# A change to a kernel

A Trainium2 kernel in raw Bass. Each change is traced through the code before it is run; then its result is given, and at the end why.

## The inputs

From the reference program:

~~~python
kernel_name = 'mk_xattn_ffn_d4_seqx_r4_1aedd6'
~~~

The reference program's inputs, by name, type and shape:

~~~text
x: float32 [4, 512, 256]
ctx_512: float32 [4, 512, 128]
L0_xattn_Wk: float32 [256, 256]
L0_xattn_bk: float32 [256]
L0_xattn_Wq: float32 [256, 256]
L0_xattn_bq: float32 [256]
L0_xattn_Wv: float32 [256, 256]
L0_xattn_bv: float32 [256]
L0_xattn_Wck: float32 [128, 256]
L0_xattn_bck: float32 [256]
L0_xattn_Wcq: float32 [256, 256]
L0_xattn_bcq: float32 [256]
L0_xattn_Wcv: float32 [128, 256]
L0_xattn_bcv: float32 [256]
L0_xattn_Wp: float32 [256, 256]
L0_xattn_bp: float32 [256]
L0_ffn_W1: float32 [1024, 256]
L0_ffn_b1: float32 [1024]
L0_ffn_W2: float32 [256, 1024]
L0_ffn_b2: float32 [256]
L1_xattn_Wq: float32 [256, 256]
L1_xattn_bq: float32 [256]
L1_xattn_Wk: float32 [128, 256]
L1_xattn_bk: float32 [256]
L1_xattn_Wv: float32 [128, 256]
L1_xattn_bv: float32 [256]
L1_xattn_Wo: float32 [256, 256]
L1_xattn_bo: float32 [256]
L1_ffn_W1: float32 [1024, 256]
L1_ffn_b1: float32 [1024]
L1_ffn_W2: float32 [256, 1024]
L1_ffn_b2: float32 [256]
L1_ffn_scale: float32 []
L2_xattn_ln1_g: float32 [256]
L2_xattn_ln1_b: float32 [256]
L2_xattn_ln2_g: float32 [256]
L2_xattn_ln2_b: float32 [256]
L2_xattn_a1_wq: float32 [16, 256, 32]
L2_xattn_a1_wk: float32 [16, 256, 32]
L2_xattn_a1_wv: float32 [16, 256, 32]
L2_xattn_a1_li1_w: float32 [512, 256]
L2_xattn_a1_li1_b: float32 [256]
L2_xattn_a1_lnx_g: float32 [256]
L2_xattn_a1_lnx_b: float32 [256]
L2_xattn_a1_lny_g: float32 [256]
L2_xattn_a1_lny_b: float32 [256]
L2_xattn_a1_ln3_g: float32 [256]
L2_xattn_a1_ln3_b: float32 [256]
L2_xattn_a1_li2_w: float32 [256, 1024]
L2_xattn_a1_li2_b: float32 [1024]
L2_xattn_a1_li3_w: float32 [1024, 256]
L2_xattn_a1_li3_b: float32 [256]
L2_xattn_a2_wq: float32 [16, 256, 32]
L2_xattn_a2_wk: float32 [16, 128, 32]
L2_xattn_a2_wv: float32 [16, 128, 32]
L2_xattn_a2_li1_w: float32 [512, 256]
L2_xattn_a2_li1_b: float32 [256]
L2_xattn_a2_lnx_g: float32 [256]
L2_xattn_a2_lnx_b: float32 [256]
L2_xattn_a2_lny_g: float32 [128]
L2_xattn_a2_lny_b: float32 [128]
L2_xattn_a2_ln3_g: float32 [256]
L2_xattn_a2_ln3_b: float32 [256]
L2_xattn_a2_li2_w: float32 [256, 1024]
L2_xattn_a2_li2_b: float32 [1024]
L2_xattn_a2_li3_w: float32 [1024, 256]
L2_xattn_a2_li3_b: float32 [256]
L2_ffn_w1_w: float32 [1024, 256]
L2_ffn_w1_s: float32 [1024]
L2_ffn_w2_w: float32 [1024, 256]
L2_ffn_w2_s: float32 [1024]
L2_ffn_h1_w: float32 [1024, 1024]
L2_ffn_h1_s: float32 [1024]
L2_ffn_h2_w: float32 [1024, 1024]
L2_ffn_h2_s: float32 [1024]
L2_ffn_w3_w: float32 [256, 1024]
L2_ffn_w3_s: float32 [256]
L3_xattn_Wq: float32 [256, 256]
L3_xattn_Wkv: float32 [512, 128]
L3_xattn_Wo: float32 [256, 256]
L3_ffn_gate_w: float32 [1024, 256]
L3_ffn_up_w: float32 [1024, 256]
L3_ffn_down_w: float32 [256, 1024]
L3_ffn_s_in: float32 [1]
L3_ffn_s_in_down: float32 [1]
~~~

## The kernel

This version passes the check below. Parts that the changes do not touch are left out, as marked.

~~~python
from collections import namedtuple
from contextlib import ExitStack
import numpy as np
import concourse.bass as bass
from concourse import mybir
P = 128
B, S, C, CC = 4, 512, 256, 128
HEADS = 16
NT = B * S // P
TB = S // P
KC = C // P
FF = 4 * C
KF = FF // P
# ... lines 14 to 26 left out
        self.sem, self.step, self.value = ctx.enter_context(nc.semaphore(name)), step, 0
    def due(self):
        self.value += self.step
        return Event(self, self.value)
# ... lines 31 to 34 left out
    def wait_ge(self, *events):
        for event in events:
            if event is not None and self.seen.get(event.by, 0) < event.value:
                self.seen[event.by] = event.value
                self.engine.wait_ge(event.by.sem, event.value)
class Banks:
    def __init__(self, aps):
        self.aps, self.free, self.n = aps, [None] * len(aps), 0
    def take(self):
        i = self.n % len(self.aps)
        self.n += 1
        return i, self.aps[i]
# ... lines 47 to 49 left out
Stats = namedtuple("Stats", "tiles t0 t1 ready var root done")
# ... lines 51 to 53 left out
Turn = namedtuple("Turn", "tiles ident bank after mm evac dst dst_low affine temp evac_after mid done")
# ... lines 55 to 67 left out
RowsOut = namedtuple("RowsOut", "at un bank dst after copied spill landing spill_read")
# ... lines 69 to 74 left out
UnitIn = namedtuple("UnitIn", "at un back raw_dram rec_dram after landing")
Divide = namedtuple("Divide", "at un back ot first after done")
ProjectOut = namedtuple("ProjectOut", "ot n t bank after mm weight")
Residual = namedtuple("Residual", "bank dst src after done")
# ... lines 79 to 85 stand in the diff
PickEven = namedtuple("PickEven", "pick lora pair bank after mm dst copy_after done")
Adapt = namedtuple("Adapt", "s w1 w2 w1e w2e even odd odd_cols scale term after w1_done w2_pool w2_vector")
PickInit = namedtuple("PickInit", "pick done")
SplitBlock = namedtuple("SplitBlock", "raw row high low after row_after copied free done")
# ... lines 90 to 96 stand in the diff
Turn16 = namedtuple("Turn16", "pieces qo bank after mm dst copy_after done")
GateUp = namedtuple("GateUp", "at x gate up bank_g bank_u after_g after_u mm_g mm_u hid alpha_g alpha_u hid_after silu done")
Down = namedtuple("Down", "bank hq Dt after mm alpha t done")
Store = namedtuple("Store", "dst src after landing")
# ... lines 101 to 106 left out
def build_program(nc, dram, out):
    ctx = ExitStack()
    with ctx:
        def sb(scope, name, shape, dt=F32):
            return scope.enter_context(nc.sbuf_tensor(name, shape, dt))
        signals = {}
        def due(name):
            if name not in signals:
                signals[name] = Signal(nc, ctx, name)
            return signals[name].due()
        def sem(event):
            return event.by.sem
# ... lines 119 to 128 left out
        add = plan.append
# ... lines 130 to 132 left out
        def load(dst, src, after=()):
# ... lines 134 to 138 left out
        bank_t = [ctx.enter_context(nc.psum_tensor(f"bank_t{i}", [P, 2, 512], F32)) for i in range(3)]
        bank_o = ctx.enter_context(nc.psum_tensor("bank_o", [P, 512], F32))
        bank_m = ctx.enter_context(nc.psum_tensor("bank_m", [P, 512], F32))
        ALL = Banks([bank_t[i][:, c, :] for i in range(3) for c in range(2)] + [bank_o[:, :], bank_m[:, :]])
        X = sb(ctx, "X", [P, NT, C])
        XT = sb(ctx, "XT", [P, B, KC, S])
        ctxT = sb(ctx, "ctxT", [P, B, S])
        xn = sb(ctx, "xn", [P, 2, TB, C])
# ... lines 147 to 150 left out
        ident = sb(ctx, "ident", [P, P])
# ... lines 152 to 158 left out
        x_in = [load(X[:, TB * b:TB * b + TB, :], dram["x"][b].rearrange("(t p) c -> p t c", p=P)) for b in range(B)]
# ... lines 160 to 173 left out
        def add_rows(dst, row, after, op=ALU.add):
# ... lines 175 to 177 left out
        xn_free = [None, None]
        bias_added = [None] * B
        never = lambda t: None
        def turn(tiles, after, evac, dst, dst_low=None, affine=None, temp=None, evac_after=(), ring=None):
            ring = ALL if ring is None else ring
            i_bank, bank = ring.take()
# ... lines 184 to 192 left out
            add(Turn(tiles, ident, bank, [*after, const_ready, free], mm, evac, dst, dst_low, affine, temp,
# ... lines 194 to 196 left out
        def copy_to(dst):
            def evac(b, k, tiles, after, more=()):
                return turn(tiles, after, "vector" if k % 2 else "scalar", dst(b, k), evac_after=more)
            return evac
        def norm_transposed(tile_of, ready, evac, width=C, gate=None, batches=range(B)):
# ... lines 202 to 204 left out
            for b in batches:
                if b == b0 + 1:
                    e_stats = norm_stats(tile_of, ready, TB * b, TB * b1 + TB)
                e_n = normalise([(xn[:, b % 2, i, 0:width], tile_of(TB * b + i), TB * b + i) for i in range(TB)],
                                [e_first if b == b0 else e_stats, xn_free[b % 2]])
                mine = []
                for k in range(width // P):
                    e_t, e_e = evac(b, k, [xn[:, b % 2, i, k * P:(k + 1) * P] for i in range(TB)], [e_n],
                                    [gate(b, e_n)] if gate else [])
                    mine.append(e_e)
                xn_free[b % 2] = e_t
                events.append(mine)
# ... lines 217 to 259 left out
        def attention(tag, scope, D, jobs, project, st, norm=None):
# ... lines 261 to 296 left out
            tiles = Banks([bank_t[i] for i in range(3)])
# ... lines 298 to 335 left out
            def project_stack(un, which):
# ... lines 337 to 340 left out
                mm, e_f, e_h, e_l = due("stack_projected"), due("stack_full"), due("stack_high"), due("stack_low")
# ... lines 342 to 405 left out
            def turn_max_rows(un, e):
                i_bank, bank = misc.take()
                mm, copied = due("rows_turned"), due("rows_copied")
# ... lines 409 to 503 left out
            def feed(upto, most=2):
                fed = []
                for _ in range(most):
                    if n_max[0] < min(upto, len(flat)):
                        un = flat[n_max[0]][0]
                        if len(un.stacked) == un.n_parts:
                            fed.append(smax(*flat[n_max[0]]))
# ... lines 511 to 523 left out
            if norm is not None:
                chores.append(norm.rest)
# ... lines 526 to 529 left out
            while n_max[0] < unit_ticks:
# ... lines 531 to 535 left out
            for un in units:
# ... lines 537 to 541 left out
                for g in range(n_groups):
                    for place, kt in enumerate(key_tiles(un.job["mode"])):
                        parts = []
                        for p in range(at.GP):
                            fed = feed(at_tick + lead + 1)
                            parts.append(probabilities(un, g * at.GP + p, kt, fed))
                            if len(pending) > lag:
                                pending.pop(0)()
# ... lines 550 to 553 left out
                        pending.append(lambda un=un, g=g, kt=kt, place=place, parts=parts: values(
# ... lines 555 to 557 left out
            while pending:
                pending.pop(0)()
            run_all()
        def project_into(dst, Wo, src=None):
            src = dst if src is None else src
            def project(b, OT, n, ready, ring, OT_free, later):
                def step(t):
                    i_bank, bank = ring.take()
                    mm, done = due("out_projected"), due("residual_added")
                    at = slice(TB * b + t, TB * b + t + 2)
                    add(ProjectOut(OT, n, t, bank, [ring.free[i_bank], *ready], mm, Wo))
                    out = Residual(bank, dst[:, at, :], src[:, at, :], [mm, bias_added[b]], done)
# ... lines 570 to 575 left out
        def load_context():
            ctx_tok = xn[:, :, :, :].rearrange("p s t c -> p (s t c)").rearrange("p (t c) -> p t c", c=CC)
            e_in = load(ctx_tok, dram["ctx_512"].rearrange("b (t p) c -> p (b t) c", p=P), xn_free)
            for b in range(B):
                e_t, e_c = turn([ctx_tok[:, TB * b + i, :] for i in range(TB)], [e_in], "scalar", ctxT[:, b, :])
            xn_free[:] = [e_t, e_t]
# ... lines 582 to 588 left out
        def L0_xattn(scope):
# ... lines 590 to 608 left out
            attention("L0", scope, 16, [
                dict(qsrc=xsrc, ksrc=xsrc, Wq=W["Wq"], Wk=W["Wk"], Wv=W["Wv"], bq=bq[:, 0, :], bk=bq[:, 1, :],
                     bv=rows["bv"], mode="causal"),
                dict(qsrc=xsrc, ksrc=csrc, Wq=W["Wcq"], Wk=Wc["Wck"], Wv=Wc["Wcv"], bq=bq[:, 2, :],
                     bk=bq[:, 3, :], bv=rows["bcv"], mode="full")], project_into(X, Wo), st, norm)
        def norm_x(src=None, evac=None, ready=never, **more):
            src = X if src is None else src
# ... lines 616 to 618 left out
        ALL_TERMS = (("high", "high"), ("high", "low"), ("low", "high"))
        def three_passes(stationary, moving, ks, parts=ALL_TERMS):
            return [(stationary(a, k), moving(b, k)) for k in range(ks) for a, b in parts]
        def split_ffn(scope, tag, src, dst, bias, W1, b1, W2, make_w, affine=None, exact=False):
            e_w = []
            xs = [{w: sb(scope, f"{tag}_x{i}_{w}", [P, KC, S], F32R) for w in ("high", "low")} for i in range(2)]
# ... lines 625 to 631 stand in the diff
                n_t[0] += 1
                return i, t32[i][:, :]
            def norm(b):
                e = norm_stats(lambda t: src[:, t, :], never, TB * b, TB * b + TB)
                e_n = normalise([(xn[:, b % 2, i, :], src[:, TB * b + i, :], TB * b + i) for i in range(TB)],
                                [e, xn_free[b % 2]])
                bias_added[b] = add_rows(dst[:, TB * b:TB * b + TB, :], bias, [e_n])
                return e_n
            def turned(b, e_n):
                events = []
                for k in range(KC):
                    tiles = [xn[:, b % 2, i, k * P:(k + 1) * P] for i in range(TB)]
                    high, low = (xs[b % 2][w][:, k, :] for w in ("high", "low"))
                    if affine is None:
                        xn_free[b % 2], e = turn(tiles, [e_n], "split", high, low, evac_after=[x_free[b % 2]])
                    else:
                        i, t = temporary()
                        g, b_ = affine
                        xn_free[b % 2], e = turn(tiles, [e_n], "affine_split", high, low,
                                                 (g[:, k:k + 1], b_[:, k:k + 1]), t, [x_free[b % 2], t_free[i]])
# ... lines 652 to 660 stand in the diff
                    i, t = temporary()
                    mm, gelu = due("hidden_summed"), due("gelu_done")
                    copier = ("scalar", "vector")[m % 2]
                    if copier == "scalar":
                        due("gelu_done")
                    split = due("hidden_split")
                    add(Hidden3(bank, terms, [ALL.free[i_bank], e_w[0], *e_x], mm, t, [mm, t_free[i]], b1[:, m:m + 1],
                                gelu, copier, h["high"][:, m, :], h["low"][:, m, :], [h_free[b % 2]], split))
                    ALL.free[i_bank] = gelu
# ... lines 670 to 704 stand in the diff
            T1, T2 = sb(scope, "L0f_T1", [P, KC, FF], F32R), sb(scope, "L0f_T2", [P, KF, C], F32R)
            scratch = sb(scope, "L0f_scratch", [P, 2, KC * FF])
            th = sb(scope, "L0f_th", [P, 2, 4])
            loads = [weight_load(W1[:, :, :], "L0_ffn_W1_T", KC), weight_load(W2[:, :, :], "L0_ffn_W2_T", KF),
# ... lines 709 to 711 left out
            def ternary(i, W, T, loaded):
                i_bank, bank = ALL.take()
# ... lines 714 to 719 left out
            split_ffn(scope, "L0f", X, X, b2, {"high": T1}, b1, {"high": T2},
                      [lambda: ternary(0, W1, T1, loads[0]), lambda: ternary(1, W2, T2, loads[1])], exact=True)
        def L1_xattn(scope):
# ... lines 723 to 735 left out
            attention("L1", scope, 16, [dict(
                qsrc=lambda b: (XT[:, b, :, :], KC, xt[b]), ksrc=lambda b: (ctxT[:, b:b + 1, :], 1, []),
                Wq=Wq, Wk=Wk, Wv=Wv, bq=bq[:, 0, :], bk=bq[:, 1, :], bv=bv, mode="full")], project_into(X, Wo), st, norm)
        def L1_ffn(scope):
            W1, W2 = sb(scope, "L1f_W1", [P, KC, FF]), sb(scope, "L1f_W2", [P, KF, C])
            b1, b2 = sb(scope, "L1f_b1", [P, KF]), sb(scope, "L1f_b2", [P, C])
            scale = sb(scope, "L1f_scale", [P, 1])
            W1e = [sb(scope, f"L1f_W1e{i}", [P, KC, FF]) for i in range(2)]
            W2e = [sb(scope, f"L1f_W2e{i}", [P, KF, C]) for i in range(2)]
# ... lines 745 to 749 left out
            hT = [sb(scope, f"L1f_hT{i}", [P, KF, S]) for i in range(2)]
            loads = [weight_load(W1[:, :, :], "L1_ffn_W1_T", KC), weight_load(W2[:, :, :], "L1_ffn_W2_T", KF),
# ... lines 752 to 756 left out
            def gate(b, e_n):
                if b not in keep:
                    keep[b] = due("lora_kept")
                    add(Keep(lora[:, b, :], xn[0:32, b % 2, 0, :], [e_n], keep[b]))
# ... lines 761 to 764 left out
            for b in range(B):
                bias_added[b] = add_rows(X[:, TB * b:TB * b + TB, :], b2, [normal_done])
            def prepare(b):
                s = b % 2
                for pair in range(4):
                    i_bank, bank = ALL.take()
                    mm, done = due("even_picked"), due("even_out")
                    add(PickEven(pick, lora[:, b, :], pair, bank, [e_pick, keep[b], ALL.free[i_bank]], mm,
                                 even[s][:, 2 * pair:2 * pair + 2, :].rearrange("p j c -> p (j c)"),
# ... lines 774 to 777 left out
                s_ = Adapt(s, W1, W2, W1e[s], W2e[s], even[s], odd[s], odd_cols, scale, term,
# ... lines 779 to 784 left out
            for b in range(B):
                if b + 1 < B:
                    weights.append(prepare(b + 1))
                w1, w2, e_w1, e_w2 = weights[b]
                for m in range(KF):
                    i_bank, bank = ALL.take()
                    mm, e_h = due("hidden_summed"), due("gelu_done")
                    add(Hidden(bank, w1, XT[:, b, :, :], KC, m, [ALL.free[i_bank], *xt[b], e_w1], mm, ACT.Gelu,
                               hT[b % 2][:, m, :], b1[:, m:m + 1], [mm, h_free[b % 2]], e_h))
                    ALL.free[i_bank] = e_h
                for t in range(TB):
                    i_bank, bank = ALL.take()
                    mm, done = due("output_summed"), due("output_added")
                    add(Output(bank[:, 0:C], hT[b % 2], w2, t, TB * b + t, [ALL.free[i_bank], e_h, *e_w2], mm, X,
                               [mm, bias_added[b]], done))
# ... lines 800 to 806 left out
        def L2_entry_norms(Y, a):
# ... lines 808 to 811 left out
            if a == "a1":
                e = norm_stats(lambda t: X[:, t, :], never)
                e = normalise([(Y[:, t, :], X[:, t, :], t) for t in range(NT)], [e])
            ready = []
            for b in range(B):
# ... lines 817 to 820 left out
                ready.append(add_rows(v, b_, [e_m]))
            return ready
        def L2_attention(scope, a, Y):
# ... lines 824 to 863 left out
            bias_added[:] = [None] * B
# ... lines 865 to 867 left out
        def L2_feed_forward(scope, a, Y, dst):
            t = f"L2f{a}"
            W1, W2 = sb(scope, f"{t}_W1", [P, KC, FF]), sb(scope, f"{t}_W2", [P, KF, C])
            b1, b2 = sb(scope, f"{t}_b1", [P, KF]), sb(scope, f"{t}_b2", [P, C])
            aff, loads = load_affine(scope, t, [f"{a}_ln3_g", f"{a}_ln3_b"])
            loads += [weight_load(W1[:, :, :], f"L2_xattn_{a}_li2_w", KC), weight_load(W2[:, :, :], f"L2_xattn_{a}_li3_w", KF),
# ... lines 874 to 878 left out
            W1s, W2s = ({w: sb(scope, f"{t}_W{i}_{w}", list(W.shape), F32R) for w in ("high", "low")}
                        for i, W in ((1, W1), (2, W2)))
# ... lines 881 to 886 left out
            split_ffn(scope, t, Z, dst, b2, W1s, b1, W2s, [lambda: split_weight(W1s, W1, loads[2]),
                                                           lambda: split_weight(W2s, W2, loads[3])],
                      affine=(aff[:, 0, :], aff[:, 1, :]))
        def L2_xattn():
            with ExitStack() as outer:
# ... lines 892 to 895 left out
                stage(lambda scope: L2_feed_forward(scope, "a2", Y, X))
        def L2_ffn(scope):
            parts = ("high", "low")
            act = [{w: sb(scope, f"L2g_act{i}_{w}", [P, 2, KF, S], F32R) for w in parts} for i in range(2)]
            xs = {w: act[1][w][:, :, 0:KC, :] for w in parts}
            raw = [sb(scope, f"L2g_raw{i}", [P, KF, P]) for i in range(2)]
            wsplit = [{w: sb(scope, f"L2g_w{i}_{w}", [P, KF, P], F32R) for w in parts} for i in range(2)]
            h32, s3 = [ctxT[:, i, :] for i in range(2)], ctxT[:, 2, 0:C]
            sc = sb(scope, "L2g_scales", [P, 4, KF])
            e_small = [load(sc[:, i, :], dram[f"L2_ffn_{n}_s_cols"]) for i, n in enumerate(("w1", "w2", "h1", "h2"))]
            e_small.append(row_load(s3, "L2_ffn_w3_s"))
            one = ([(n, m, KC) for m in range(KF) for n in ("w1", "w2")]
                   + [(n, m, KF) for n in ("h1", "h2") for m in range(KF)] + [("w3", m, KC) for m in range(KF)])
# ... lines 909 to 932 left out
            def passes(terms, after):
                s = Passes(terms, after, due("block_summed"))
                add(s)
                return s.mm
            def layer(src, ks, e_src, dst, e_free, scale, what):
                for m in range(KF):
                    n, w, e_w = next_block()
                    banks = []
                    for b2 in range(2):
                        i_bank, bank = ALL.take()
                        e_mm = passes([(bank, three_passes(lambda a, k: w[a][:, k, :],
                                                           lambda b, k, b2=b2: src[b][:, b2, k, :], ks), True, True)],
                                      [ALL.free[i_bank], e_w, *e_src])
                        banks.append((i_bank, bank, e_mm))
                    block_free[n % 2] = e_mm
                    if what == "gated":
                        n, w_up, e_w = next_block()
                    for b2, (i_bank, bank, e_g) in enumerate(banks):
                        up, e_u = None, None
                        if what == "gated":
                            i_up, up = ALL.take()
                            e_u = e_mm = passes([(up, three_passes(lambda a, k: w_up[a][:, k, :],
                                                                   lambda b, k, b2=b2: src[b][:, b2, k, :], ks),
                                                  True, True)], [ALL.free[i_up], e_w])
# ... lines 957 to 961 left out
                        copied, done = due("hidden_acted"), due("hidden_halves")
                        add(HiddenTile(bank, sc[:, 0 if what == "gated" else scale, m:m + 1],
                                       ACT.Silu if what == "gated" else ACT.Gelu, up, sc[:, 1, m:m + 1], h32[i],
                                       [e_g, h_free[i], *e_small], acted, [e_u], gated,
                                       dst["high"][:, b2, m, :], dst["low"][:, b2, m, :], e_free, copied, done))
                        ALL.free[i_bank] = acted
                        if what == "gated":
                            ALL.free[i_up] = gated
                        e_h = h_free[i] = done
                    if what == "gated":
# ... lines 972 to 991 stand in the diff
                    return turn(tiles, after, "split", xs["high"][:, b % 2, k, :], xs["low"][:, b % 2, k, :],
                                evac_after=[e_free])
                return norm_transposed(lambda t: X[:, t, :], never, evac, batches=range(2 * pair, 2 * pair + 2))
# ... lines 995 to 998 left out
            e_x = [e for mine in xt for e in mine]
            e_out = None
            for pair in range(2):
                e_mm, e_h = layer(xs, KC, e_x, act[0], [e_out], None, "gated")
                e_mm1, e_h1 = layer(act[0], KF, [e_h], act[1], [e_mm], 2, "gelu")
                e_mm, e_h = layer(act[1], KF, [e_h1], act[0], [e_mm1], 3, "gelu")
                if pair == 0:
                    xt = norm_pair(1, e_mm)
                    e_x = [e for mine in xt for e in mine]
                e_out = output(pair, act[0], [e_h])
        def L3_xattn(scope):
# ... lines 1010 to 1020 left out
            bias_added[:] = [None] * B
            attention("L3", scope, 16, [dict(
                qsrc=lambda b: (XT[:, b, :, :], KC, xt[b]), ksrc=lambda b: (ctxT[:, b:b + 1, :], 1, [e_ctx]),
                Wq=Wq, Wk=Wk, Wv=Wv, bq=None, bk=None, bv=None, mode="full")], project_into(X, Wo), st, norm)
        q4 = Stage()
        def L3_ffn(scope):
            Gt, Ut = sb(scope, "L3f_GT", [P, KC, FF], BF16), sb(scope, "L3f_UT", [P, KC, FF], BF16)
            Dt = sb(scope, "L3f_DT", [P, KF, C], BF16)
# ... lines 1029 to 1048 left out
            def push(item, then):
                round_one()
                half.append((item, then))
# ... lines 1052 to 1060 left out
            def transposed(s, qo, pieces, dst, after, copy_after=()):
                for i in range(0, len(pieces), 4):
                    part = pieces[i:i + 4]
                    i_bank, bank = ALL.take()
# ... lines 1065 to 1070 left out
            with ExitStack() as inner:
# ... lines 1072 to 1079 left out
                for i, (n, s_in) in enumerate((("gate", 10), ("up", 10), ("down", 11))):
# ... lines 1081 to 1084 left out
                    def turn_weights(s, qo, e, n=n):
                        if n == "down":
                            for m in range(KC):
                                transposed(s, qo, [m * FF + h * P for h in range(KF)],
                                           lambda j, m=m: Dt[:, 4 * j:4 * j + 4, m * P:(m + 1) * P], [e])
                        else:
                            Wt = Gt if n == "gate" else Ut
                            for k in range(KC):
                                transposed(s, qo, [m * C + k * P for m in range(KF)],
# ... lines 1094 to 1100 left out
            hq = [sb(scope, f"L3f_hq{i}", [P, KF, P], BF16) for i in range(2)]
            e_st = norm_stats(lambda t: X[:, t, :], never)
            xq_free, hid_free, hq_free, x_ready = [None, None], [None, None], [None, None], {}
            def x_part(b):
                e_n = normalise([(xn[:, b % 2, i, :], X[:, TB * b + i, :], TB * b + i) for i in range(TB)],
                                [e_st, xn_free[b % 2]])
                item = quantise(xn[:, b % 2, :, :].rearrange("p t c -> p (t c)"), TB * C, col[:, 10:11], [e_n])
                xn_free[b % 2] = item["read"]
# ... lines 1109 to 1113 left out
            def hidden_part(t, e_x):
# ... lines 1115 to 1165 left out
        def tensor_program(pe):
            e = pe.engine
            def accumulate(out_, terms, first=True, last=True):
                for i, (w, x) in enumerate(terms):
                    mm = e.matmul(out_, w, x, start=first and i == 0, stop=last and i == len(terms) - 1)
                return mm
            for s in plan:
# ... lines 1173 to 1176 left out
                elif kind is Turn:
                    pe.wait_ge(*s.after)
                    for i, tile in enumerate(s.tiles):
                        mm = e.transpose(s.bank[:, i * P:(i + 1) * P], tile, s.ident[:, :])
                    mm.then_inc(sem(s.mm), 1)
                elif kind is ProjectStack:
                    src, ks, _ = s.un.job[s.which + "src"](s.un.b)
# ... lines 1184 to 1187 left out
                elif kind is ProjectValues:
                    src, ks, _ = s.un.job["ksrc"](s.un.b)
# ... lines 1190 to 1221 left out
                elif kind is Scores:
                    if s.smax is not None:
                        m = s.smax
                        st, causal = m.at.st, m.un.job["mode"] == "causal"
                        n_keys = P * (m.qt + 1) if causal else S
# ... lines 1227 to 1236 left out
                    if s.logits is not None:
# ... lines 1238 to 1241 left out
                        for c in range(2):
                            rows, slot = head_rows(st, x.s, c, st.K + 2)
                            mm = e.matmul(x.tile[:, c, q0:S], st.KS[x.un.buf][rows, slot, x.kt * P:(x.kt + 1) * P],
                                          st.QS[x.un.buf][rows, slot, q0:S], start=True, stop=not causal)
# ... lines 1246 to 1249 left out
                elif kind is TurnRows:
                    pe.wait_ge(*s.after)
                    for t in range(TB):
# ... lines 1253 to 1257 left out
                        mm = e.transpose(s.bank[0:n, t * P:(t + 1) * P], rows, ident[:, :])
                    mm.then_inc(sem(s.mm), 1)
                elif kind is Values:
# ... lines 1261 to 1265 left out
                    else:
                        cuts = [(k0 if mode == "causal" else 0, S, False)]
                    heads = [(p, c) for p in range(len(s.parts)) for c in range(2)]
                    for i, (q0, q1, masked) in enumerate(cuts):
                        for p, c in heads:
                            pb, _, i_d, _ = s.parts[p]
# ... lines 1272 to 1281 left out
                elif kind is ProjectOut:
                    pe.wait_ge(*s.after)
                    for i in range(2):
                        at = slice((s.t + i) * P, (s.t + i + 1) * P)
                        mm = accumulate(s.bank[:, i * C:(i + 1) * C],
                                        [(s.ot[:, u, at], s.weight[:, u, :]) for u in range(s.n)])
                    mm.then_inc(sem(s.mm), 1)
                elif kind is Ternary:
# ... lines 1290 to 1298 stand in the diff
                        mm = e.matmul(s.bank[:, j * C:(j + 1) * C], s.pick[:, 2 * s.pair + j, :], s.lora, start=True,
                                      stop=True)
                    mm.then_inc(sem(s.mm), 1)
                elif kind is Hidden:
# ... lines 1303 to 1305 left out
                elif kind is Output:
                    pe.wait_ge(*s.after)
                    accumulate(s.bank, [(s.h[:, m, s.t * P:(s.t + 1) * P], s.weight[:, m, :])
                                        for m in range(KF)]).then_inc(sem(s.mm), 1)
                elif kind is Passes:
                    pe.wait_ge(*s.after)
                    for out_, terms, first, last in s.terms:
                        mm = accumulate(out_, terms, first, last)
# ... lines 1314 to 1324 left out
                elif kind is Down:
                    pe.wait_ge(*s.after)
                    accumulate(s.bank, [(s.hq[:, m, :], s.Dt[:, m, :]) for m in range(KF)]).then_inc(sem(s.mm), 1)
        def vector_program(dve):
            e, step = dve.engine, own["vector"]
            for s in plan:
# ... lines 1331 to 1334 left out
                elif kind is Stats:
                    for t, tile, ready in zip(range(s.t0, s.t1), s.tiles, s.ready):
# ... lines 1337 to 1395 left out
                elif kind is Smax:
                    n_keys = P * (s.qt + 1) if s.un.job["mode"] == "causal" else S
# ... lines 1398 to 1401 left out
                    e.tensor_reduce(neg, s.tile[:, :, 0:n_keys], AX.X, ALU.max, negate=True).then_inc(sem(s.done), 1)
# ... lines 1403 to 1436 left out
                elif kind is Hidden3:
                    if s.copier == "vector":
                        dve.wait_ge(s.gelu, *s.high_after)
                        e.tensor_copy(s.high, s.t).then_inc(step.sem, 1)
                        dve.wait_ge(step.due())
# ... lines 1442 to 1448 stand in the diff
                    dve.wait_ge(s.copied)
                    e.tensor_tensor(s.low, s.src, s.high.bitcast(F32), ALU.subtract).then_inc(sem(s.done), 1)
                elif kind is Adapt:
                    dve.wait_ge(*s.after)
# ... lines 1453 to 1456 left out
                    for k in range(KC):
                        for i in range(LORA_HALF):
                            at = slice(i * C, (i + 1) * C)
# ... lines 1460 to 1463 left out
                    for m in range(1, KF, 2):
# ... lines 1465 to 1471 left out
                        if m < KF - 1:
# ... lines 1473 to 1476 left out
                elif kind is SplitBlock:
# ... lines 1478 to 1482 left out
                    dve.wait_ge(s.copied)
                    e.tensor_tensor(s.low, s.raw, s.high.bitcast(F32), ALU.subtract).then_inc(sem(s.done), 1)
                elif kind is HiddenTile:
                    if s.up is not None:
                        dve.wait_ge(s.acted, *s.up_after)
                        e.scalar_tensor_tensor(out=s.h, in0=s.up, scalar=s.up_scale, in1=s.h, op0=ALU.mult,
# ... lines 1489 to 1497 stand in the diff
                    dve.wait_ge(s.reduced)
                    e.reciprocal(g, c).then_inc(step.sem, 1)
                    dve.wait_ge(step.due())
# ... lines 1501 to 1505 left out
                elif kind is Quantise:
# ... lines 1507 to 1509 left out
                    e.tensor_reduce(am, s.src.rearrange("p (n k) -> p n k", k=BLOCK), AX.X, ALU.max,
# ... lines 1511 to 1547 left out
                elif kind is Down:
                    dve.wait_ge(s.mm)
                    e.scalar_tensor_tensor(out=X[:, s.t, :], in0=s.bank, scalar=s.alpha, in1=X[:, s.t, :], op0=ALU.mult,
# ... lines 1551 to 1553 left out
        def scalar_program(act):
            e = act.engine
            for s in plan:
# ... lines 1557 to 1563 left out
                elif kind is Turn and s.evac not in ("vector", "affine_vector", "both_vector"):
                    act.wait_ge(s.mm, *s.evac_after)
                    if s.evac == "scalar":
                        e.activation(s.dst, s.bank, ACT.Copy).then_inc(sem(s.done), 1)
                    elif s.evac == "split":
                        e.activation(s.dst, s.bank, ACT.Copy).then_inc(sem(s.mid), 1)
# ... lines 1570 to 1585 left out
                elif kind is ValuesOut and s.un.job["bv"] is None:
                    D = s.at.D
                    act.wait_ge(*s.after)
                    e.activation(s.at.st.V[s.i_v][:, s.t0:s.t0 + s.n, :, 0:D],
                                 s.bank[:, 0:s.n * HEADS * D].rearrange("p (t h d) -> p t h d", t=s.n, d=D),
                                 ACT.Copy).then_inc(sem(s.done), 1)
                elif kind is RowsOut:
                    act.wait_ge(*s.after)
                    e.activation(s.dst, s.bank, ACT.Copy).then_inc(sem(s.copied), 1)
                elif kind is Logits:
                    q0 = P * s.kt if s.un.job["mode"] == "causal" else 0
                    act.wait_ge(*s.exp_after)
                    e.activation(s.at.Pr[s.pb][:, :, q0:S], s.tile[:, :, q0:S], ACT.Exp,
                                 scale=s.at.scale).then_inc(sem(s.exp), 1)
                elif kind is CopyGroup:
                    act.wait_ge(*s.after)
                    e.activation(s.raw, bank_o[:, :], ACT.Copy).then_inc(sem(s.done), 1)
# ... lines 1603 to 1605 left out
                                 accum_out=s.th[:, s.i, 0:1]).then_inc(sem(s.abs_done), 1)
                elif kind is Hidden3:
                    act.wait_ge(*s.t_free)
                    e.activation(s.t, s.bank, ACT.Gelu, bias=s.bias).then_inc(sem(s.gelu), 1)
# ... lines 1610 to 1615 stand in the diff
                elif kind is Keep:
                    act.wait_ge(*s.after)
                    e.activation(s.dst, s.src, ACT.Copy).then_inc(sem(s.done), 1)
                elif kind is PickEven:
                    act.wait_ge(*s.copy_after)
                    e.activation(s.dst, s.bank, ACT.Copy).then_inc(sem(s.done), 1)
# ... lines 1622 to 1624 left out
                elif kind is SplitBlock:
# ... lines 1626 to 1630 left out
                    e.activation(s.high, s.raw, ACT.Copy).then_inc(sem(s.copied), 1)
                elif kind is HiddenTile:
# ... lines 1633 to 1635 left out
                    e.activation(s.high, s.h, ACT.Copy).then_inc(sem(s.copied), 1)
                elif kind is Turn16:
                    n = len(s.pieces) * P
                    act.wait_ge(s.mm, *s.copy_after)
                    e.activation(s.dst, s.bank[:, 0:n].rearrange("p (j n) -> p j n", n=P),
                                 ACT.Copy).then_inc(sem(s.done), 1)
# ... lines 1642 to 1644 left out
        def gpsimd_program(pool):
            e, step = pool.engine, own["gpsimd"]
            for s in plan:
# ... lines 1648 to 1651 left out
                elif kind is Constants:
                    e.memset(ident[:, :], 0.0)
# ... lines 1654 to 1658 left out
                    e.affine_select(out=ident[:, :], in_=ident[:, :], compare_op=ALU.not_equal, fill=1.0, base=0,
# ... lines 1660 to 1667 left out
                    e.tensor_copy(ident16[:, :], ident[:, :]).then_inc(sem(s.done), 1)
# ... lines 1669 to 1718 left out
                elif kind is SumsIn:
                    pool.wait_ge(s.landing.before, *s.after)
                    e.dma_start(s.rec[:, :], s.den_dram.rearrange("h (i f) -> (h i) f", f=s.at.st.H * S // P)).then_inc(
                        sem(s.landing.done), 16)
                elif kind is Inverse:
                    pool.wait_ge(s.landing.before, s.done, s.out_after)
                    e.dma_start(s.rec_dram.rearrange("h (i f) -> (h i) f", f=s.at.st.H * S // P), s.rec[:, :]).then_inc(
                        sem(s.landing.done), 16)
                elif kind is UnitIn:
# ... lines 1728 to 1731 left out
                    e.dma_start(s.back[:, 1, :], s.rec_dram.unsqueeze(1).to_broadcast([H, D, S])).then_inc(
# ... lines 1733 to 1788 left out
        def sync_program(sp):
            e = sp.engine
            for s in plan:
# ... lines 1792 to 1811 left out
                elif kind is RowsOut and s.landing is not None:
                    sp.wait_ge(s.landing.before, s.copied, s.spill_read)
# ... lines 1814 to 1866 left out
~~~

## The check

Each version is built for the chip and then run in the instruction-level simulator with its race detector on. The run must end, and the outputs must be finite and agree with the reference within bounds. A version can fail by a data race, a semaphore race, a deadlock, NaN or inf, wrong values, a read of memory that it has not written, or a refusal by the build. The simulator fills memory that was never written with NaN and refuses most reads of bytes that still belong to an earlier tile.

## Change 1, to the kernel above

~~~diff
--- before.py
+++ after.py
@@ -79,7 +79,8 @@
 Hidden = namedtuple("Hidden", "bank weight src ks m after mm func out bias act_after done")
 Output = namedtuple("Output", "bank h weight t at after mm dst add_after done")
 Hidden3 = namedtuple("Hidden3", "bank terms after mm t t_free bias gelu copier high low high_after split")
-Output3 = namedtuple("Output3", "bank terms after mm dst at add_after done")
+OutputT = namedtuple("OutputT", "bank terms after mm t t_free copied")
+TurnAdd = namedtuple("TurnAdd", "t bank after mm dst add_after done")
 Ternary = namedtuple("Ternary", "i w T th scratch after abs_done bank bank_free mm done")
 SplitWeight = namedtuple("SplitWeight", "src high low after copied done")
 Keep = namedtuple("Keep", "dst src after done")
@@ -90,7 +91,7 @@
 Gated = namedtuple("Gated", "bank_g terms_g after_g mm_g bank_u terms_u after_u mm_u")
 HiddenTile = namedtuple("HiddenTile", "bank scale func up up_scale h after acted up_after gated high low copy_after copied done")
 Passes = namedtuple("Passes", "terms after mm")
-AddBank = namedtuple("AddBank", "dst bank after done")
+OutputOut = namedtuple("OutputOut", "t bank after done")
 WeightScale = namedtuple("WeightScale", "w col i s_in maxed reduced done")
 Quantise = namedtuple("Quantise", "src n gs s after inv scaled")
 RoundFp4 = namedtuple("RoundFp4", "s n after q_free rounded done")
@@ -625,7 +626,7 @@
             hs = [{w: sb(scope, f"{tag}_h{i}_{w}", [P, KF, S], F32R) for w in ("high", "low")} for i in range(2)]
             t32 = [sb(scope, f"{tag}_t{i}", [P, S]) for i in range(2)]
             t_free, x_free, h_free, n_t = [None, None], [None, None], [None, None], [0]
-            w_moving = ALL_TERMS[:1] + ALL_TERMS[2:] if exact else ALL_TERMS
+            out_T, out_free = [sb(scope, f"{tag}_outT{i}", [P, S])[:, :] for i in range(KC)], [None] * KC
             w_stationary = ALL_TERMS[:2] if exact else ALL_TERMS
             def temporary():
                 i = n_t[0] % 2
@@ -652,9 +653,11 @@
                         t_free[i] = e
                     events.append(e)
                 return events
-            def hidden(b, e_x):
+            def hidden(b, e_x, to_turn):
                 h = hs[b % 2]
                 for m in range(KF):
+                    if m == 2 and to_turn:
+                        turn_out(*to_turn.pop(0))
                     i_bank, bank = ALL.take()
                     terms = three_passes(lambda a, k: W1[a][:, k, m * P:(m + 1) * P],
                                          lambda x, k: xs[b % 2][x][:, k, :], KC, w_stationary)
@@ -670,35 +673,43 @@
                     e_h = t_free[i] = split
                 x_free[b % 2] = mm
                 return e_h
-            def output(b, e_h, tiles=range(TB)):
-                for t in tiles:
-                    at, tile_at = TB * b + t, slice(t * P, t * P + P)
-                    i_bank, bank = ALL.take()
-                    terms = three_passes(lambda x, m: hs[b % 2][x][:, m, tile_at], lambda a, m: W2[a][:, m, :], KF,
-                                         w_moving)
-                    mm, done = due("output_summed"), due("output_added")
-                    add(Output3(bank[:, 0:C], terms, [ALL.free[i_bank], e_w[1], e_h], mm, dst, at,
-                                [mm, bias_added[b]], done))
-                    ALL.free[i_bank] = done
+            def output(b, e_h, c):
+                i_bank, bank = ALL.take()
+                terms = three_passes(lambda a, m: W2[a][:, m, c * P:(c + 1) * P], lambda x, m: hs[b % 2][x][:, m, :], KF,
+                                     w_stationary)
+                mm, copied = due("output_summed"), due("output_out")
+                add(OutputT(bank, terms, [ALL.free[i_bank], e_w[1], e_h], mm, out_T[c], [mm, out_free[c]], copied))
+                ALL.free[i_bank] = copied
                 h_free[b % 2] = mm
+                return b, c, copied
+            def turn_out(b, c, copied):
+                i_bank, bank = ALL.take()
+                mm, done = due("output_turned"), due("output_added")
+                add(TurnAdd(out_T[c], bank, [ALL.free[i_bank], copied], mm,
+                            dst[:, TB * b:TB * b + TB, c * P:(c + 1) * P], [mm, bias_added[b]], done))
+                ALL.free[i_bank], out_free[c] = done, mm
             e_x, behind = turned(0, norm(0)), None
             e_w.append(make_w[0]())
             if exact:
                 e_w.append(make_w[1]())
             e_first = norm(1)
+            to_turn = []
             for b in range(B):
-                e_h = hidden(b, e_x)
+                e_h = hidden(b, e_x, to_turn)
                 e_n = e_first if b == 0 else norm(b + 1) if b + 1 < B else None
                 if b == 0 and not exact:
                     e_w.append(make_w[1]())
                 if behind:
-                    output(*behind, range(0, TB // 2))
+                    to_turn.append(output(*behind, 0))
                 if e_n:
                     e_x = turned(b + 1, e_n)
                 if behind:
-                    output(*behind, range(TB // 2, TB))
+                    to_turn.append(output(*behind, 1))
+                    turn_out(*to_turn.pop(0))
                 behind = (b, e_h)
-            output(*behind)
+            to_turn += [output(*behind, c) for c in range(KC)]
+            while to_turn:
+                turn_out(*to_turn.pop(0))
         def L0_ffn(scope):
             W1, W2 = sb(scope, "L0f_W1", [P, KC, FF]), sb(scope, "L0f_W2", [P, KF, C])
             b1, b2 = sb(scope, "L0f_b1", [P, KF]), sb(scope, "L0f_b2", [P, C])
@@ -972,20 +983,29 @@
                         block_free[n % 2] = e_mm
                 return e_mm, e_h
             def output(pair, src, e_src):
-                banks = [ALL.take() for _ in range(2 * TB)]
+                banks = [ALL.take() for _ in range(2 * KC)]
                 for m in range(KF):
                     n, w, e_w = next_block()
                     for i, (i_bank, bank) in enumerate(banks):
-                        at = slice(i % TB * P, i % TB * P + P)
-                        e_mm = passes([(bank[:, 0:C], [(src[b][:, i // TB, m, at],
-                                                        w[a][:, 0:KC, :].rearrange("p k n -> p (k n)"))
-                                                       for a, b in ALL_TERMS], m == 0, m == KF - 1)],
+                        e_mm = passes([(bank, three_passes(lambda a, k: w[a][:, i % KC, :],
+                                                           lambda b, k: src[b][:, i // KC, m, :], 1), m == 0, m == KF - 1)],
                                       [e_w, *e_src] + ([ALL.free[i_bank]] if m == 0 else []))
                     block_free[n % 2] = e_mm
+                out_T = [xn[:, i // KC, 2 * (i % KC):2 * (i % KC) + 2, :].rearrange("p t c -> p (t c)") for i in range(2 * KC)]
+                copies = []
                 for i, (i_bank, bank) in enumerate(banks):
-                    done = due("output_added")
-                    add(AddBank(X[:, 2 * TB * pair + i, :], bank[:, 0:C], [e_mm], done))
+                    copied = due("output_out")
+                    add(OutputOut(out_T[i], bank, [e_mm, xn_free[i // KC]], copied))
+                    ALL.free[i_bank] = copied
+                    copies.append(copied)
+                for i in range(2 * KC):
+                    i_bank, bank = ALL.take()
+                    mm, done = due("output_turned"), due("output_added")
+                    at = 2 * TB * pair + TB * (i // KC)
+                    add(TurnAdd(out_T[i], bank, [ALL.free[i_bank], copies[i]], mm,
+                                X[:, at:at + TB, i % KC * P:(i % KC + 1) * P], [mm], done))
                     ALL.free[i_bank] = done
+                    xn_free[i // KC] = mm
                 return e_mm
             def norm_pair(pair, e_free):
                 def evac(b, k, tiles, after, more=()):
@@ -1290,9 +1310,14 @@
                     pe.wait_ge(s.bank_free, s.abs_done)
                     e.matmul(s.bank[:, 0:1], ones[:, :], s.th[:, s.i, 0:1], start=True,
                              stop=True).then_inc(sem(s.mm), 1)
-                elif kind in (Hidden3, Output3):
+                elif kind in (Hidden3, OutputT):
                     pe.wait_ge(*s.after)
                     accumulate(s.bank, s.terms).then_inc(sem(s.mm), 1)
+                elif kind is TurnAdd:
+                    pe.wait_ge(*s.after)
+                    for i in range(TB):
+                        mm = e.transpose(s.bank[:, i * P:(i + 1) * P], s.t[:, i * P:(i + 1) * P], ident[:, :])
+                    mm.then_inc(sem(s.mm), 1)
                 elif kind is PickEven:
                     pe.wait_ge(*s.after)
                     for j in range(2):
@@ -1442,7 +1467,10 @@
                     else:
                         dve.wait_ge(Event(s.gelu.by, s.gelu.value + 1))
                     e.tensor_tensor(s.low, s.t, s.high.bitcast(F32), ALU.subtract).then_inc(sem(s.split), 1)
-                elif kind in (Output3, Output):
+                elif kind is TurnAdd:
+                    dve.wait_ge(*s.add_after)
+                    e.tensor_tensor(s.dst, s.dst, s.bank.rearrange("p (t c) -> p t c", c=P), ALU.add).then_inc(sem(s.done), 1)
+                elif kind is Output:
                     dve.wait_ge(*s.add_after)
                     e.tensor_tensor(s.dst[:, s.at, :], s.dst[:, s.at, :], s.bank, ALU.add).then_inc(sem(s.done), 1)
                 elif kind is SplitWeight:
@@ -1489,9 +1517,6 @@
                                                op1=ALU.mult).then_inc(sem(s.gated), 1)
                     dve.wait_ge(s.copied)
                     e.tensor_tensor(s.low, s.h, s.high.bitcast(F32), ALU.subtract).then_inc(sem(s.done), 1)
-                elif kind is AddBank:
-                    dve.wait_ge(*s.after)
-                    e.tensor_tensor(s.dst, s.dst, s.bank, ALU.add).then_inc(sem(s.done), 1)
                 elif kind is WeightScale:
                     c, g, al = (s.col[:, 3 * s.i + i:3 * s.i + i + 1] for i in range(3))
                     e.tensor_reduce(g, s.w, AX.X, ALU.max, apply_absolute_value=True).then_inc(sem(s.maxed), 1)
@@ -1610,6 +1635,12 @@
                     if s.copier == "scalar":
                         act.wait_ge(s.gelu, *s.high_after)
                         e.activation(s.high, s.t, ACT.Copy).then_inc(sem(s.gelu), 1)
+                elif kind is OutputOut:
+                    act.wait_ge(*s.after)
+                    e.activation(s.t, s.bank, ACT.Copy).then_inc(sem(s.done), 1)
+                elif kind is OutputT:
+                    act.wait_ge(*s.t_free)
+                    e.activation(s.t, s.bank, ACT.Copy).then_inc(sem(s.copied), 1)
                 elif kind is SplitWeight:
                     act.wait_ge(*s.after)
                     e.activation(s.high, s.src, ACT.Copy).then_inc(sem(s.copied), 1)
~~~

### Trace

1. The diff, in order.
 - Namedtuples: `Output3` becomes `OutputT` and `TurnAdd`; `AddBank` becomes `OutputOut`.
 - `split_ffn`: `w_moving` goes; `out_T` (KC = 2 SBUF tiles, [128, 512] F32, 2 KiB per partition each) and `out_free = [None, None]` arrive.
 - `hidden`: takes `to_turn`; pops one entry at m == 2.
 - `output(b, e_h, c)`: one [128, 512] bank per column chunk c; new semaphore "output_out". `turn_out`: four transposes into one bank; new semaphore "output_turned"; sets `out_free[c]`.
 - Driver loop and tail: order of outputs and turns over b = 0..3.
 - `L2_ffn.output`: 4 banks instead of 8; stages in `xn`; turns and adds into X.
 - Engine programs: PE gains OutputT and TurnAdd; Vector gains TurnAdd and loses Output3 and AddBank; Scalar gains OutputOut and OutputT.

2. Arithmetic of `output`. The stationary operand is `W2[a][:, m, c * P:(c + 1) * P]`, [128, 128]; the moving operand is `hs[b % 2][x][:, m, :]`, [128, 512]. The result is [128 columns, 512 tokens] F32, exactly one 2 KiB bank. In L0, W2 is `{"high": T2}`; does any term ask for "low" of it? `w_stationary = ALL_TERMS[:2]` is (high, high), (high, low), and `three_passes` gives the first name to the stationary side. Only "high" is asked of W2. Closed.

3. Arithmetic of `TurnAdd`. Transpose i takes `s.t[:, i * P:(i + 1) * P]`, [columns, tokens], and lands [tokens, columns] at bank columns 128i to 128i+127. The add views the bank as [128, 4, 128] and the destination is `dst[:, TB * b:TB * b + TB, c * P:(c + 1) * P]`, also [128, 4, 128]. Shapes and places agree. Vector has one PSUM input and one SBUF input, which the Trainium skill allows. `ident` was already waited for by the earlier Turns on PE through `const_ready`.

4. Semaphores. "output_summed" and "output_turned" rise on PE, "output_out" on Scalar, "output_added" on Vector. Each `due` sits next to its `add`, so values follow plan order on the raising engine. In `hidden`, `turn_out` runs before that trip's take and `due` calls, so it does not split them. Closed.

5. Deadlock. Every wait in the new records names an event made earlier in the plan: `copied` before the turn, the turn's `mm` before its add, an earlier turn's `mm` for `out_free`. All engines walk the plan in the same order, so no cycle arises.

6. Reuse of hs. `output` sets `h_free[b % 2] = mm` for c = 0 and again for c = 1. hidden(2) reads `h_free[0]` after both outputs of batch 0 were recorded in trip b = 1. MATMULs complete in program order by the Trainium skill (TensorE page), so the later `mm` covers both. Closed.

7. Reuse of `out_T[c]`. The Scalar copy waits `[mm, out_free[c]]`, with `out_free[c]` as recorded when `output` is called. This protects only if the previous occupant's `turn_out` was called before. Question: is that so on each trip? By hand, (batch, c):
 - b = 0: hidden(0), queue empty; `behind` None.
 - b = 1: hidden(1), queue empty; output(0,0); output(0,1); pop turns (0,0). Queue [(0,1)]. `out_free[0]` = turn(0,0).
 - b = 2: hidden(2) at m == 2 turns (0,1), setting `out_free[1]` = turn(0,1). output(1,0) waits turn(0,0); output(1,1) waits turn(0,1); turn (1,0). Queue [(1,1)].
 - b = 3: hidden(3) turns (1,1). output(2,0) waits turn(1,0); output(2,1) waits turn(1,1); turn (2,0). Queue [(2,1)].
 In the steady trips the hidden pop always comes between two uses of `out_T[1]`.

8. The tail: `to_turn += [output(*behind, c) for c in range(KC)]` with `behind` = (3, e_h) and (2,1) still queued. No hidden(4) pops it. output(3,0) waits `out_free[0]` = turn(2,0), which is right. output(3,1) records `[mm, out_free[1]]` with `out_free[1]` still turn(1,1). Only afterwards does `while to_turn:` call turn_out for (2,1), which reads `out_T[1]`.

9. Does some other wait order these two? PE order at the tail: OutputT(3,0), OutputT(3,1), TurnAdd(2,1), TurnAdd(3,0), TurnAdd(3,1). Scalar writes `out_T[1]` for (3,1) after `mm` of OutputT(3,1) and the old turn(1,1). TurnAdd(2,1) on PE waits `ALL.free[i_bank]` and copied(2,1).
 The bank ring has 8 entries. Counting takes back from turn(2,1): output(3,1), output(3,0), turn(2,0), output(2,1), output(2,0), hidden m = 7, m = 6, m = 5. The reused bank belongs to hidden(3), m = 5, freed by its gelu, which precedes the copy of (3,1) on Scalar. So PE does not wait for the new copy, and the copy does not wait for the transposes: its `mm` rises before TurnAdd(2,1) begins.

10. So the Scalar write of `out_T[1]` with batch 3 data and the PE reads of `out_T[1]` for batch 2 are unordered, both starting as OutputT(3,1) ends. Some transposes may read batch 2 and others batch 3. This follows from printed lines, for every call of `split_ffn`, first in `L0_ffn`.

11. `L2_ffn.output`: `out_T[i]` is `xn[:, i // KC, 2 * (i % KC):…]`, four disjoint [128, 512] pieces covering both xn slots. The copies wait `xn_free[i // KC]`; norm_pair(1) has set both before output(0). After the turns, `xn_free[i // KC] = mm` holds the later of the two. Four banks accumulate across m with `m == 0` first and `m == KF - 1` last, each in its own bank. The copies wait the final `e_mm`. No fault.

12. Space. `out_T` adds 4 KiB per partition inside `split_ffn`. In L0 the printed tiles are X 16, XT 16, ctxT 8, xn 8, W 16, T 16, scratch 16, xs 16, hs 64, t32 4, out_T 4: 184 KiB plus small ones, under the roughly 208 KiB the Trainium skill gives for SBUF. In the L2 feed-forward X, XT, ctxT, xn, W, the splits, xs, hs, t32 and out_T make 184 KiB as well, before Y, whose shape is left out; that total cannot be formed in full.

13. Weighing. The orders and shapes elsewhere close. The missing edge in step 9 exists on every schedule, and the race detector is on; wrong values would be its consequence if it went unnoticed. A refusal for space is possible but not shown. The forecast is a data race on `out_T[1]`, between the Scalar copy of (3,1) and the PE transposes of (2,1), at the end of the first `split_ffn`.

Verdict before the run: it fails with a data race (chance of passing: 4 in 100).

### Result

The version failed with a data race.

~~~text
RaceCondition: Single-core race (core 0)
WRITE(L0f_outT1) without proper synchronization with prior op READ(L0f_outT1) which is PE instruction #2607, but this WRITE is only synchronized with PE instructions through #2606.
Prior Instruction I-5275 :  PE Matmult wait:S[output_out]>=6 out=[dt.float32@bank_t2_set+512:[[1024, 128], [1, 128]]] in=[dt.float32@ident_set:[[128, 128], [1, 128]], dt.float32@L0f_outT1_set:[[512, 128], [1, 128]]] start_tensor_calc=True stop_tensor_calc=True is_transpose=True tile_size=(128, 128) tile_position=(0, 0) 
Current Instruction I-26058 : ACT Activation wait:S[output_summed]>=8 out=[dt.float32@L0f_outT1_set:[[512, 128], [1, 512]]] in=[dt.float32@bank_t2_set:[[1024, 128], [1, 512]], 0, 1, 0] func=ActivationFunctionType.Copy  update:S[output_out]++1
~~~

## Trying a fix

Step 8 found this. PE instruction #2607, waiting `output_out>=6`, is the first transpose of (2,1); the ACT write, waiting `output_summed>=8`, is the copy of (3,1) into `L0f_outT1`. `turn_out` of (2,1) must precede the call `output(*behind, 1)`, so that `out_free[1]` names it.

~~~diff
--- before.py
+++ after.py
@@ -708,5 +708,7 @@
                     turn_out(*to_turn.pop(0))
                 behind = (b, e_h)
-            to_turn += [output(*behind, c) for c in range(KC)]
+            to_turn.append(output(*behind, 0))
+            turn_out(*to_turn.pop(0))
+            to_turn.append(output(*behind, 1))
             while to_turn:
                 turn_out(*to_turn.pop(0))
~~~

The copy of (3,1) now waits for the turn of (2,1), and (3,0) still waits for (2,0). Both waits name events made earlier in the plan, so no cycle arises, and no tile is added. The turn of (2,1) takes a bank last used by a `hidden` record of batch 3. The remaining risk is a fault in later stages, above all the staging through `xn` in `L2_ffn`, which the first race kept from running; its printed waits close. Chance of passing: 87 in 100.

The patched version passed the check.

The run confirms that the race is gone and that no later stage, `L2_ffn` included, holds a fault that this check finds; the patched version was not run on a chip. The patch cures the fault and keeps the whole change. It gives up only the old issue order at the tail: the matmuls of (3,1) now follow the transposes of (2,1), and the copy of (3,1) waits for them.

## Why change 1 failed

The deciding rule comes from the code: `output` captures `out_free[c]` when it is called, so the turn that reads the tile has to be recorded first where, as here, no other wait orders the write after the read. Before the change no staging tile stood here. Vector added each bank straight into `dst`, and `ALL.free[i_bank] = done` protected the bank.

On a chip (not run) the engines synchronise only through semaphores, by the Trainium skill's architecture page, so some of batch 3's values could be read from `out_T[1]` and added to batch 2's rows.

The trace in hindsight. Steps 8 to 10 decided it, with the bank count of step 9 showing no other order. Recounted, the eight takes back from turn(2,1) do reach hidden m = 5 in the failing version.

Step 12's L0 list adds up: 16+16+8+8+16+16+16+16+64+4+4 = 184 KiB. The patched version's pass settles the doubt about space, the L2 feed-forward included, where `Y` was left out. Step 11's clearance of `L2_ffn.output` is supported by the same pass, since the patch leaves those lines alone. Step 3's `ident` wait rested on Turn lines partly left out.

To carry over. When a staging buffer's free event is captured as each record is built and its readers are deferred in a queue, run the loop and the drain after it by hand: each reader must be recorded before the next writer of the same buffer, unless another wait orders that write after the read.
